# A change to a kernel

A Trainium2 kernel in Tile. Each change is traced through the code before it is run; then its result is given, and at the end why.

## The inputs

From the reference program:

~~~python
kernel_name = 'mk_adj_preln_d4_adj_128_24b017'
~~~

The reference program's inputs, by name, type and shape:

~~~text
x: float32 [2708, 128]
adj: float32 [2708, 2708]
L0_gnn_W1: float32 [128, 128]
L0_gnn_b1: float32 [128]
L0_gnn_W2: float32 [128, 128]
L0_gnn_b2: float32 [128]
L1_gnn_W: float32 [128, 128]
L1_gnn_a: float32 [1, 256]
L2_gnn_W_self: float32 [128, 128]
L2_gnn_W_neigh: float32 [128, 128]
L3_gnn_kernel: float32 [128, 128]
L3_gnn_bias: float32 [128]
~~~

## The kernel

This version passes the check below. Parts that the changes do not touch are left out, as marked.

~~~python
from contextlib import ExitStack
import concourse.bass as bass
import concourse.tile as tile
from concourse import mybir
from concourse.masks import make_identity
from concourse._compat import with_exitstack
F32 = mybir.dt.float32
U32 = mybir.dt.uint32
BF16 = mybir.dt.bfloat16
AF = mybir.ActivationFunctionType
ALU = mybir.AluOpType
AX = mybir.AxisListType
PSUM = bass.MemoryType.PSUM
DRAM = bass.MemoryType.DRAM
P = 128
TOPK = 4
PER = P - 3
BIG = float(2**23)
@with_exitstack
def kernel_body(
    ctx: ExitStack,
    tc: tile.TileContext,
# ... lines 23 to 35 left out
):
    nc = tc.nc
    N, D = x.shape
    assert D == P
    T = -(-N // P)
    TAIL = N - (T - 1) * P
    KBS = [(k0, min(512, N - k0)) for k0 in range(0, N, 512)]
    NKB = len(KBS)
    GROUPS = [(t, min(t + 4, T)) for t in range(0, T, 4)]
    L0_RES = 5
    TAIL_RES = 6
    def width(t):
        return TAIL if t == T - 1 else P
    def cols(t):
        return slice(t * P, t * P + width(t))
    consts = ctx.enter_context(tc.tile_pool(name="consts", bufs=1))
    keep = ctx.enter_context(tc.tile_pool(name="keep", bufs=1))
    small = ctx.enter_context(tc.tile_pool(name="small", bufs=2))
    lay = ctx.enter_context(tc.tile_pool(name="lay", bufs=1))
    big_open = ExitStack()
    big = big_open.enter_context(tc.tile_pool(name="big", bufs=4))
    dram = ctx.enter_context(tc.tile_pool(name="dram", bufs=1, space=DRAM))
    ps_s = ctx.enter_context(tc.tile_pool(name="ps_s", bufs=2, space=PSUM))
    ps_a = ctx.enter_context(tc.tile_pool(name="ps_a", bufs=1, space=PSUM))
    def pin(ins):
        return tc.keep_in_program_order(ins)
    class Ordered:
        def __init__(self, engine):
            self.engine = engine
        def __getattr__(self, name):
            return lambda *a, **k: pin(getattr(self.engine, name)(*a, **k))
# ... lines 67 to 69 left out
    def tile_at(i):
        return pools.get("at", int)(i)
    def chunk(i):
        if i in resident:
            return resident[i]
        if i >= T - pools["n"]:
            c = resident[i] = pools["res"].tile([P, N + 1], F32, name=f"res{i}")
        else:
            c = big.tile([P, N + 1], F32, name="chunk", tag="big")
        t = tile_at(i)
        pin(nc.sync.dma_start(c[: width(t), :N], adjT[t * P : t * P + width(t), :]))
        if i == T - 1:
            pools["apart"] = True
        return c
    def last_rows():
        pools["apart"] = False
        for g in range(1, 4):
            pin(
                nc.sync.dma_start(
                    resident[T - 1][32 * g : 32 * g + TAIL, :N], adjT[(T - 1) * P :, :]
                )
            )
    def spread(y, queue):
        for g in range(1, 4):
            queue.dma_start(y[32 * g : 32 * g + TAIL, T - 1, :], y[:TAIL, T - 1, :])
    COLS = [(0, 2), (2, 4), (4, 8), (8, 12), (12, 16), (16, 20), (20, T)]
    HELD = 29
    AGAIN = 12
    LAST_ROWS = 16
    BANKWISE = 18
    rows_open = ExitStack()
    l0 = ExitStack()
    kept = l0.enter_context(tc.tile_pool(name="l0_kept", bufs=1))
    first_pass = ExitStack()
    blocks = first_pass.enter_context(tc.tile_pool(name="blocks", bufs=1, side="right"))
    held = blocks.tile([P, HELD, 512], F32, name="held")
    tail = blocks.tile([P, N], F32, name="tail")
    xs = keep.tile([P, T, D], F32, name="xs")
    nc.vector.memset(xs[:, T - 1, :], 0.0)
    def load_x(t0, t1):
        pin(
            nc.sync.dma_start(
                xs[:, t0:t1, :], x[t0 * P : t1 * P, :].rearrange("(t p) f -> p t f", p=P)
            )
        )
# ... lines 115 to 117 left out
    def take(i, b):
        if i < BANKWISE and free_late and not (b == 1 and len(free) > T - 1 - BANKWISE):
            return free_late.pop(0)
        return free.pop(0)
    def give(i, b):
        box, k = places.pop((i, b))
        (free if box is held else free_late).append((box, k))
# ... lines 125 to 146 left out
    def load_uppers(c):
        t0, t1 = COLS[c]
        e = t1 * P
        for i in range(t0, min(t1, T - 1)):
            r = slice(i * P, (i + 1) * P)
            if i < LAST_ROWS:
                u = uppers[i] = big.tile([P, N + 1], F32, name="upper", tag="big")
# ... lines 154 to 157 left out
            if i == LAST_ROWS:
                uppers["last"] = big.tile([P, N + 1], F32, name="upper", tag="big")
# ... lines 160 to 163 left out
    def load_tail(g):
        pin(nc.sync.dma_start(tail[32 * g : 32 * g + TAIL, :], adjT[(T - 1) * P :, :]))
# ... lines 166 to 172 left out
    ident = consts.tile([P, P], F32, name="ident")
    make_identity(nc, ident)
    ones = consts.tile([P, P], F32, name="ones")
    nc.vector.memset(ones, 1.0)
    ln_eps = consts.tile([P, 1], F32, name="ln_eps")
    nc.vector.memset(ln_eps, 1e-5)
    d2_eps = consts.tile([P, 1], F32, name="d2_eps")
    nc.vector.memset(d2_eps, 1e-10)
    def load_w(name, w):
        t = consts.tile([P, P], F32, name=name)
        nc.gpsimd.dma_start(t, w)
        return t
    def load_b(name, b):
        t = consts.tile([P, P], F32, name=name)
        nc.gpsimd.dma_start(t, bass.AP(tensor=b.tensor, offset=b.offset, ap=[[0, P], [1, P]]))
        return t
# ... lines 189 to 193 left out
    a_nat = consts.tile([P, 2], F32, name="a_nat")
# ... lines 195 to 198 left out
    ident_b = consts.tile([P, P], BF16, name="ident_b")
    nc.vector.tensor_copy(ident_b, ident)
    ones_b = consts.tile([P, P], BF16, name="ones_b")
    nc.vector.memset(ones_b, 1.0)
    behind = consts.tile([P, T], F32, name="behind")
    nc.gpsimd.iota(behind, [[-P, T]], base=N, channel_multiplier=-1, allow_small_or_imprecise_dtypes=True)
    forty = consts.tile([P, 1], F32, name="forty")
    nc.vector.memset(forty, 40.0)
    above = consts.tile([P, P], BF16, name="above")
# ... lines 208 to 211 left out
    DUP = slice(P, P + 3)
    at_place = consts.tile([P, P + 3], F32, name="at_place")
# ... lines 214 to 217 left out
    at_tile = consts.tile([P, T], F32, name="at_tile")
    nc.gpsimd.iota(at_tile, [[1, T]], base=0, channel_multiplier=0, allow_small_or_imprecise_dtypes=True)
    own_id = consts.tile([P, T], F32, name="own_id")
    nc.gpsimd.iota(own_id, [[0, T]], base=0, channel_multiplier=1, allow_small_or_imprecise_dtypes=True)
    vals = consts.tile([P, 5, T], BF16, name="vals")
    nc.vector.tensor_copy(vals[:, 0, :], own_id)
    nc.vector.tensor_copy(vals[:, 1, :], at_tile)
    empty = consts.tile([P, 5, T], BF16, name="empty")
# ... lines 226 to 238 left out
    source = consts.tile([P, 2], F32, name="source")
# ... lines 240 to 243 left out
    LAST = -(-(N - (T - 1) * PER + 4) // 16) * 16
    HALF = KBS[NKB // 2][0]
    table = dram.tile([P * (T - 1) + LAST, N], F32, name="table")
    knot_at = dram.tile([T * PER, 1], F32, name="knot_at")
    turn = [0]
    def evacuate(dst, src):
        turn[0] ^= 1
        if turn[0]:
            nc.vector.tensor_copy(dst, src)
        else:
            nc.scalar.copy(dst, src)
    def acc(b):
        return ps_a.tile([P, 512], F32, name=f"acc{b}")
    def warm(p, n):
        for _ in range(n):
            pin(
                nc.tensor.matmul(
                    p, ident_b, ident_b[:, None, :].to_broadcast([P, 4, P]), start=True, stop=True
                )
            )
    def span(g):
        return slice(GROUPS[g][0] * P, min(GROUPS[g][1] * P, N))
    def layernorm_relu(dst, g):
        t0, t1 = GROUPS[g]
        n = t1 - t0
        st = small.tile([P, 4, 6], F32, name="ln_st")
        mv = small.tile([P, 4, 2], F32, name="ln_mv")
        rs = small.tile([P, 4], F32, name="ln_rs")
        for t in range(t0, t1):
            nc.vector.bn_stats(st[:, t - t0, :], xs[:, t, :])
            nc.vector.bn_aggr(mv[:, t - t0, :], st[:, t - t0, :])
        root = nc.scalar.activation(rs[:, :n], mv[:, :n, 1], AF.Sqrt, bias=ln_eps)
        nc.vector.reciprocal(rs[:, :n], rs[:, :n])
        nm = small.tile([P, 4], F32, name="ln_nm")
# ... lines 278 to 280 left out
        for t in range(t0, t1):
            o = t - t0
            nc.scalar.activation(
                dst[:, t, :],
                xs[:, t, :],
                AF.Relu,
                scale=rs[:, o : o + 1],
# ... lines 288 to 290 left out
    def scale_nodes(dst, src, v, t0, t1):
        nc.vector.tensor_tensor(
            dst[:, t0:t1, :],
            src[:, t0:t1, :],
            v[:, t0:t1, None].to_broadcast([P, t1 - t0, D]),
            ALU.mult,
        )
    def inv_sqrt(name, v):
        r = small.tile([P, T], F32, name=name + "_s")
        nc.scalar.activation(r, v, AF.Sqrt)
        d = keep.tile([P, T], F32, name=name)
        nc.vector.reciprocal(d, r)
        return d
    def transposed(dst, src, g, copy=evacuate):
        t0, t1 = GROUPS[g]
        p = ps_s.tile([P, 512], F32, name="ps")
        for t in range(t0, t1):
            o = (t - t0) * P
            nc.tensor.transpose(
                p[:, o : o + width(t)], src[: width(t), t, :], ident[: width(t), : width(t)]
            )
        copy(dst[:, span(g)], p[:, : span(g).stop - span(g).start])
    def node_product(srcT, w, g, use, behind=False):
        t0, t1 = GROUPS[g]
        p = ps_s.tile([P, 4, P], F32, name="ps")
        for t in range(t0, t1):
            if w is None:
                nc.tensor.transpose(p[: width(t), t - t0, :], srcT[:, cols(t)], ident)
            else:
                mm = nc.tensor.matmul(
                    p[: width(t), t - t0, :], srcT[:, cols(t)], w, start=True, stop=True
                )
                if behind and t == t0:
# ... lines 324 to 326 left out
    def aggregate(y, done, more=None, kept=0, back=1, first=1):
        out = [acc(b) for b in range(NKB)]
        last = T - pools["n"]
        def product(i, b):
            k0, n = KBS[b]
            r = slice(32 * (b % 4), 32 * (b % 4) + TAIL) if i == T - 1 else slice(0, P)
            nc.tensor.matmul(
                out[b][:, :n],
                y[r, tile_at(i), :],
                chunk(i)[r, k0 : k0 + n],
                start=(i == 0),
                stop=(i == T - 2),
            )
        for i in range(last):
            if more is not None:
                more(i)
            resident[i] = chunk(i)
            if i > 2 and T - 1 in resident and pools["apart"]:
                last_rows()
            for b in range(NKB):
                product(i, b)
            if i < last - kept:
                del resident[i]
            if i >= back and (i - back) % 2 == 0:
                absent = [j for j in range(last, T) if j not in resident]
                for j in absent[: first if i == back else 1]:
                    chunk(j)
        if more is not None:
            for i in range(last, T):
                more(i)
        for b in range(NKB):
            product(T - 1, b)
        for b in range(NKB):
            for i in range(last, T - 1):
                product(i, b)
            if b:
                done(b - 1, out)
        done(NKB - 1, out)
    NG = len(GROUPS)
    degs = keep.tile([P, T], F32, name="degs")
    nc.vector.memset(degs, 1.0)
    h0 = lay.tile([P, T, D], F32, name="h0", tag="Z")
    h0T = lay.tile([P, N], F32, name="h0T", tag="T")
    y1 = lay.tile([P, T, D], F32, name="y1", tag="Y")
    hw2 = lay.tile([P, T, D], F32, name="hw2", tag="H")
# ... lines 372 to 374 left out
    def normed0(g):
        t0, t1 = GROUPS[g]
        n = t1 - t0
        st = small.tile([P, 4, 6], F32, name="ln_st")
        mv = small.tile([P, 4, 2], F32, name="ln_mv")
        rs = small.tile([P, 4], F32, name="ln_rs")
        nm = small.tile([P, 4], F32, name="ln_nm")
        for o in range(n):
            dve.bn_stats(st[:, o, :], xs[:, t0 + o, :])
        for o in range(n):
            dve.bn_aggr(mv[:, o, :], st[:, o, :])
        act.activation(rs[:, :n], mv[:, :n, 1], AF.Sqrt, bias=ln_eps)
        scales0[g] = mv, rs, nm
    def relu0(g):
# ... lines 389 to 395 left out
        for o in range(n):
            act.activation(
                h0[:, t0 + o, :],
                xs[:, t0 + o, :],
                AF.Relu,
                scale=rs[:, o : o + 1],
                bias=nm[:, o : o + 1],
            )
    def turned0(g):
        t0, t1 = GROUPS[g]
        p = acc(g % 2)
        for t in range(t0, t1):
            o = (t - t0) * P
            pe.transpose(
                p[:, o : o + width(t)], h0[: width(t), t, :], ident[: width(t), : width(t)]
            )
        return p
    def weighted0(g):
        t0, t1 = GROUPS[g]
        for x_, (dst, w) in enumerate(((y1, w1), (hw2, w2))):
            p = acc(2 + 2 * x_ + g % 2)
            for t in range(t0, t1):
                o = (t - t0) * P
                pe.matmul(p[: width(t), o : o + P], h0T[:, cols(t)], w, start=True, stop=True)
            for a, e, n in ((t0, min(t1, T - 1), P), (max(t0, T - 1), t1, TAIL)):
                if a < e:
# ... lines 422 to 425 left out
    quarters = consts.tile([P, 1], F32, name="quarters")
    nc.vector.tensor_reduce(
        quarters, ident.rearrange("p (q r) -> p r q", r=32)[:, 0:1, :], AX.X, ALU.add
    )
    totals = lay.tile([P, N], F32, name="totals", tag="U")
    dinv = keep.tile([P, T], F32, name="dinv")
    root = small.tile([P, T], F32, name="dinv_s")
    sums = {}
    SUMMED = 3
    def ones_sum(c, i):
        if c not in sums:
            sums[c] = ps_s.tile([P, 512], F32, name="ps")
# ... lines 438 to 447 left out
        pe.matmul(
            sums[c][g : g + 32, : e - o], ones[:w, :32], v, start=(i < 4), stop=(i + 4 >= T)
        )
    def finish(c):
        t0, t1 = COLS[c]
        p = ps_s.tile([P, 512], F32, name="ps")
# ... lines 454 to 456 left out
        for t in range(t0, t1):
            w = width(t)
            rhs = quarters if c in sums else ones[:, 0:1]
            pe.matmul(
                p[:w, t - t0 : t - t0 + 1], totals[:, cols(t)], rhs, start=True, stop=True
            )
        e = min(t1, T - 1)
# ... lines 464 to 473 left out
        if t1 == T:
            spread(y1, nc.gpsimd)
    def add(dst, src):
        dve.tensor_tensor(dst, dst, src, ALU.add)
# ... lines 478 to 490 left out
    def add_columns(c):
        t0, t1 = COLS[c]
        b, o = t0 // 4, P * (t0 % 4)
        e = min(t1 * P, N)
        for i in range(t0, T - 1):
            box, k = places[i, b]
            add(totals[:, t0 * P : e], box[:, k, o : o + e - t0 * P])
# ... lines 498 to 548 left out
    for n_, tag in enumerate("ZT"):
        more = lay.tile([P, 5, 512], F32, name=f"more{n_}", tag=tag)
        free_late.extend((more, k) for k in range(5))
    AHEAD = {0: 2, 1: 2, 2: 3, 3: 4, 4: 4}
    for c in range(len(COLS) - 2):
# ... lines 554 to 562 left out
        if c == 4:
            dve.tensor_tensor(xs, xs, b2[:, None, :].to_broadcast([P, T, D]), ALU.add)
        steps = [(i, b) for i in range(t0, t1) for b in range(NKB)]
        for x_, (i, b) in enumerate(steps):
# ... lines 567 to 591 left out
    uT = lay.tile([P, N], F32, name="u1T", tag="U")
    z = lay.tile([P, T, D], F32, name="z", tag="Z")
    zT = lay.tile([P, N], F32, name="zT", tag="T")
    sq = keep.tile([P, T, 1], F32, name="sq")
    parts = [kept.tile([P, 4, 4, 32], BF16, name=f"parts{i}") for i in range(2)]
    for v in parts:
        nc.vector.memset(v, 0.0)
    rest = kept.tile([P, T, 2], F32, name="rest")
    sq_rows = kept.tile([P, N], BF16, name="sq_rows")
    nc.vector.memset(z[:, T - 1, :], 0.0)
    def make_z(t, p):
        w = width(t)
        nc.vector.scalar_tensor_tensor(
            z[:w, t, :], p, dinv[:w, t : t + 1], b1[:w, :], op0=ALU.mult, op1=ALU.add
        )
    def z_natural(g):
        t0, t1 = GROUPS[g]
        p = ps_s.tile([P, 4, P], F32, name="ps")
        for t in range(t0, t1):
            pe.transpose(p[: width(t), t - t0, :], uT[:, cols(t)], ident)
        for t in range(t0, t1):
            make_z(t, p[: width(t), t - t0, :])
        zv = z[:, t0:t1, :]
        nc.vector.scalar_tensor_tensor(zv, zv, 0.1, zv, op0=ALU.mult, op1=ALU.max)
        for t in range(t0, t1):
            junk = small.tile([P, D], F32, name="junk")
            nc.scalar.activation(junk, z[:, t, :], AF.Square, accum_out=sq[:, t, :])
    def z_turned(g):
        t0, t1 = GROUPS[g]
        p = ps_s.tile([P, 512], F32, name="ps")
# ... lines 622 to 631 left out
        def four(v):
            return v.to_broadcast([P, n, 4])
        nc.vector.tensor_scalar(b0, four(r0), -0.5, None, op0=ALU.mult)
        nc.vector.scalar_tensor_tensor(
            r1, r0, -0.5, part[:, :n, 0, 0:1], op0=ALU.mult, op1=ALU.subtract
        )
        nc.vector.tensor_copy(b1_, four(r1))
        nc.vector.tensor_tensor(r2, r1, part[:, :n, 0, 1:2], ALU.subtract)
        nc.vector.tensor_copy(b2_, four(r2))
    def z_rows(g):
# ... lines 642 to 644 left out
        for t in range(t0, t1):
            o = (t - t0) * P
            w = width(t)
            pe.matmul(
                p[:, o : o + w],
                part[:w, t - t0].rearrange("p g c -> p (g c)"),
                ident_b[:w, :w],
                start=True,
                stop=True,
            )
        evacuate(sq_rows[:, span(g)], p[:, : span(g).stop - span(g).start])
    BANKS = (NKB - 1, *range(NKB - 1))
# ... lines 657 to 667 left out
    res_rows = rows_open.enter_context(tc.tile_pool(name="rows", bufs=1, side="right"))
    res = l0.enter_context(tc.tile_pool(name="l0_res", bufs=1))
    FRONT = 8
    pools.update(
        res=res_rows, n=L0_RES, at=lambda i: i if i == T - 1 else (i + FRONT) % (T - 1)
    )
    for i in (T - 2, T - 1):
        chunk(i)
    last_rows()
    top_v = res.tile([P, T, 8], F32, name="top_v")
    top_i = res.tile([P, T, 8], U32, name="top_i")
    LATE = T - 5
    strips = []
    nc.vector.memset(top_v[:, T - 1, :], 0.0)
    def strip(t):
        if t in (LATE, T - 2, T - 1):
            i = T - L0_RES + (LATE, T - 2, T - 1).index(t)
            return res_rows.tile([P, N + 1], F32, name=f"strip{t}", tag=f"res{i}")[:, :N]
        if t > LATE:
            return lay.tile([P, N], F32, name=f"strip{t}", tag="UZ"[t - LATE - 1])
        return big.tile([P, N + 1], F32, name="strip", tag="big")[:, :N]
    for t in range(T):
# ... lines 690 to 692 left out
        for bs in (range(4), range(4, NKB)):
            for b in bs:
                k0, n = KBS[b]
                mm = nc.tensor.matmul(
                    zz[b][:w, :n], zT[:, cols(t)], zT[:, k0 : k0 + n], start=True, stop=False
                )
                if t == 1 and b == 0:
                    pin(mm)
            for b in bs:
                k0, n = KBS[b]
                g = 32 * (b % 4)
                nc.tensor.matmul(
                    zz[b][:w, :n],
                    ones_b[g : g + 3, :w],
                    sq_rows[g : g + 3, k0 : k0 + n],
                    start=False,
                    stop=True,
                )
                copied = nc.scalar.copy(s[:w, k0 : k0 + n], zz[b][:w, :n])
# ... lines 712 to 715 left out
        if t == 4:
            with tc.issue_after(copied.ins):
                nc.scalar.preload_act_table_set("natural_log_exp_and_others")
    near_u = res.tile([P, T, TOPK], U32, name="near_u")
    near_t = small.tile([P, T, TOPK], U32, name="near_t")
    def row_numbers(w, t0, t1):
        i, q, u = (v[:w, t0:t1, :TOPK] for v in (top_i, near_t, near_u))
        nc.vector.tensor_scalar(q, i, 7, None, op0=ALU.logical_shift_right)
        nc.vector.tensor_scalar(u, i, 127, None, op0=ALU.bitwise_and)
        nc.vector.scalar_tensor_tensor(u, u, float(T), q, op0=ALU.mult, op1=ALU.add)
    def find_last(t):
        w = width(t)
        pin(nc.vector.max_index(top_i[:w, t, :], top_v[:w, t, :], strips[t][:w, :]))
    sim = res.tile([P, T, TOPK], F32, name="sim")
    pin(
        nc.vector.scalar_tensor_tensor(
            sim, top_v[:, :, :TOPK], -2.0, sq.to_broadcast([P, T, TOPK]), op0=ALU.mult, op1=ALU.add
        )
    )
    pin(nc.vector.tensor_scalar(sim, sim, 0.0, None, op0=ALU.max))
# ... lines 736 to 739 left out
    deg2 = small.tile([P, T, 1], F32, name="deg2")
    pin(nc.vector.tensor_reduce(deg2, sim, AX.X, ALU.add))
    deg2s = small.tile([P, T], F32, name="deg2s")
    pin(nc.vector.tensor_tensor(deg2s, deg2[:, :, 0], degs, ALU.add))
    dinv2 = keep.tile([P, T], F32, name="dinv2")
# ... lines 745 to 747 left out
    y2 = lay.tile([P, T, D], F32, name="y2", tag="Y")
    ydr = dram.tile([P * T, D], F32, name="ydr")
    for i in range(4):
        resident[i] = chunk(i)
    for t0, t1 in ((FRONT, 15), (15, T), (0, FRONT)):
        for t in range(t0, t1):
            if t % 5 in (1, 3):
                nc.scalar.mul(y2[:, t, :], hw2[:, t, :], dinv2[:, t : t + 1])
            else:
                nc.vector.tensor_scalar(
                    y2[:, t, :], hw2[:, t, :], dinv2[:, t : t + 1], None, op0=ALU.mult
                )
        pin(
            nc.sync.dma_start(
                ydr.rearrange("(p t) f -> p t f", t=T)[:, t0:t1, :], y2[:, t0:t1, :]
            )
        )
    for t in range(LATE, T):
        find_last(t)
    wgT = consts.tile([P, P], F32, name="wgT")
    wga = consts.tile([P, 2], F32, name="wga")
    rep = consts.tile([P, P], F32, name="rep")
    wrow = consts.tile([P, P], F32, name="wrow")
    p = ps_s.tile([P, 512], F32, name="ps")
    pin(nc.tensor.transpose(p[:, :P], wg, ident))
    nc.vector.tensor_copy(wgT, p[:, :P])
    p = ps_s.tile([P, 512], F32, name="ps")
    nc.tensor.matmul(p[:, :2], wgT, a_nat, start=True, stop=True)
    nc.vector.tensor_copy(wga, p[:, :2])
    nc.vector.tensor_scalar(rep, ones, wga[:, 1:2], None, op0=ALU.mult)
    nc.tensor.matmul(
        p[:, P : 2 * P], wga[:, 1:2].to_broadcast([P, P]), ident, start=True, stop=True
    )
    nc.vector.tensor_copy(wrow, p[:, P : 2 * P])
    row_numbers(P, LATE, T - 1)
    row_numbers(TAIL, T - 1, T)
    simd = res.tile([P, T, TOPK], F32, name="simd")
    nc.vector.tensor_tensor(
        simd, sim, dinv2[:, :, None].to_broadcast([P, T, TOPK]), ALU.mult
    )
    near_p = res.tile([P, 1], U32, name="near_p")
    simd_p = res.tile([P, 1], F32, name="simd_p")
    nc.vector.memset(near_p, 0)
    nc.vector.memset(simd_p, 0.0)
    for k in range(TOPK):
        for dst, src in ((near_p, near_u), (simd_p, simd)):
            nc.scalar.dma_start(dst[32 * k : 32 * k + TAIL, :], src[:TAIL, T - 1, k : k + 1])
    four_w = res.tile([P, 32], F32, name="four_w")
    nc.vector.tensor_tensor(four_w, ident[:, 0:32], ident[:, 32:64], ALU.add)
    nc.vector.tensor_tensor(four_w, four_w, ident[:, 64:96], ALU.add)
    nc.vector.tensor_tensor(four_w, four_w, ident[:, 96:128], ALU.add)
    space = res.tile([P, P], BF16, name="space")
    def gathered(idx):
        g = res.tile([P, D], F32, name="gath", bufs=22)
        pin(
            nc.gpsimd.indirect_dma_start(
                out=g[: idx.shape[0], :],
                out_offset=None,
                in_=ydr[:, :],
                in_offset=bass.IndirectOffsetOnAxis(ap=idx, axis=0),
            )
        )
        pin(nc.gpsimd.memset(space, 0.0))
        return g
    def add_near(t, engine=nc.vector):
        for k in range(TOPK):
            g = gathered(near_u[:, t, k : k + 1])
            engine.scalar_tensor_tensor(
                xs[:, t, :],
                g,
                simd[:, t, k : k + 1],
                xs[:, t, :],
                op0=ALU.mult,
                op1=ALU.add,
            )
            engine = nc.vector if engine is nc.vector else dve
    def vec(name, n=T, dt=F32):
        return keep.tile([P, n], dt, name=name)
    u2T = lay.tile([P, N], F32, name="u2T", tag="U")
    h1 = lay.tile([P, T, D], F32, name="h1", tag="H")
    hT = lay.tile([P, N], F32, name="h1T", tag="T")
    row_all = lay.tile([P, N], F32, name="row_all", tag="Z")
# ... lines 830 to 833 left out
    def turned_h(g, p):
        t0, t1 = GROUPS[g]
        for t in range(t0, t1):
            o = (t - t0) * P
            nc.tensor.transpose(
                p[:, o : o + width(t)], h1[: width(t), t, :], ident[: width(t), : width(t)]
            )
    def copy_h(g, p):
        act.copy(hT[:, span(g)], p[:, : span(g).stop - span(g).start])
    turned, stats = {}, {}
    def turned_u(g, s2, engine):
        k0, n = KBS[g]
        t0, t1 = GROUPS[g]
        act.copy(u2T[:, k0 : k0 + n], s2[:, :n])
        p = turned[g] = ps_s.tile([P, 4, P], F32, name="ps")
        for t in range(t0, t1):
            engine.transpose(p[: width(t), t - t0, :], u2T[:, cols(t)], ident)
        stats[g] = tuple(
            small.tile([P, 4, *n], F32, name="ln_" + name)
            for name, n in (("st", (6,)), ("mv", (2,)), ("rs", ()), ("nm", ()))
        )
    def x1(g):
        for t in range(*GROUPS[g]):
            w = width(t)
            dve.scalar_tensor_tensor(
                xs[:w, t, :],
                turned[g][:w, t - GROUPS[g][0], :],
                dinv2[:w, t : t + 1],
                xs[:w, t, :],
                op0=ALU.mult,
                op1=ALU.add,
            )
    def moments(*tiles):
        for t in tiles:
            dve.bn_stats(stats[t // 4][0][:, t % 4, :], xs[:, t, :])
        for t in tiles:
            dve.bn_aggr(stats[t // 4][1][:, t % 4, :], stats[t // 4][0][:, t % 4, :])
    def roots(g):
        _, mv, rs, _ = stats[g]
        n = GROUPS[g][1] - GROUPS[g][0]
        act.activation(rs[:, :n], mv[:, :n, 1], AF.Ln, bias=ln_eps)
        act.activation(rs[:, :n], rs[:, :n], AF.Exp, scale=-0.5)
    def scales(g):
        _, mv, rs, nm = stats[g]
        n = GROUPS[g][1] - GROUPS[g][0]
        dve.scalar_tensor_tensor(
            nm[:, :n], mv[:, :n, 0], -1.0, rs[:, :n], op0=ALU.mult, op1=ALU.mult
        )
    def normed(*tiles):
        for t in tiles:
            _, _, rs, nm = stats[t // 4]
            o = t % 4
            act.activation(
                h1[:, t, :],
                xs[:, t, :],
                AF.Relu,
                scale=rs[:, o : o + 1],
                bias=nm[:, o : o + 1],
            )
    def terms_row(g, p, engine=nc.tensor):
        k0, n = KBS[g]
        engine.matmul(p[:, :n], rep, hT[:, k0 : k0 + n], start=True, stop=True)
        act.copy(row_all[:, k0 : k0 + n], p[:, :n])
    def terms_turned(g):
        if not r_ps:
            r_ps.append(acc(0))
        for t in range(*GROUPS[g]):
            nc.tensor.transpose(
                r_ps[0][: width(t), t : t + 1], row_all[:1, cols(t)], ident[:1, :1]
            )
    c_ps = []
    CC = 64
    def column_terms(g):
        for t in range(*GROUPS[g]):
            pin(
                nc.tensor.matmul(
                    c_ps[0][: width(t), CC + t : CC + t + 1], hT[:, cols(t)], wga[:, 0:1], start=True, stop=True
                )
            )
# ... lines 913 to 916 left out
    def done_l0(g, s2):
        turned_u(g, s2[g], nc.tensor if g < E4 else pe)
        if g >= E4:
            return
# ... lines 921 to 924 left out
        if g == E3:
            last_turn.append(acc(1))
            turned_h(g - 1, last_turn[0])
            dve.tensor_reduce(top_a, r_ps[0][:, 256:384], AX.X, ALU.max)
            dve.tensor_scalar(w_a, r_nat[:, :FRONT], top_a, None, op0=ALU.subtract)
            return
        if g:
            p = ps_s.tile([P, 512], F32, name="ps")
# ... lines 933 to 935 left out
        if g:
            terms_row(g - 1, ps_s.tile([P, 512], F32, name="ps"))
# ... lines 938 to 940 left out
            r_ = slice(*GROUPS[g - 1])
            dve.tensor_copy(r_nat[:, r_], r_ps[0][:, r_])
        if g == 2:
            dve.tensor_reduce(hi_a, r_nat[:, :FRONT], AX.X, ALU.max)
            nc.tensor.matmul(
                r_ps[0][:, 256:384], hi_a.to_broadcast([P, P]), ident, start=True, stop=True
            )
        for t in late[g]:
            add_near(t, dve)
    for t in range(15):
        add_near(t)
    aggregate(y2, done_l0, lambda i: spread(y2, nc.sync) if i == 4 else None, kept=4, back=5)
    near_late = {
        t: [gathered(near_u[:, t, k : k + 1]) for k in range(TOPK)] for t in (T - 3, T - 2)
    }
    last_four = gathered(near_p)
    def natural(*tiles):
        for t in tiles:
            w = width(t)
            prod = res.tile([P, D], F32, name="prod", bufs=2)
            dve.scalar_tensor_tensor(
                prod[:w, :],
                h1[:w, t, :],
                1.0,
                wrow[:w, :],
                op0=ALU.mult,
                op1=ALU.mult,
                accum_out=r_nat[:w, t : t + 1],
            )
    def rows_of(g, p):
        t0, t1 = GROUPS[g]
        for t in range(t0, t1):
            w = width(t)
            o = (t - t0) * P
            pe.transpose(
                p[:, o : o + w], r_nat[:w, t : t + 1].to_broadcast([w, P]), ident[:w, :w]
            )
    def as_row(g, p):
        k0, n = KBS[g]
        act.copy(row_all[:, k0 : k0 + n], p[:, :n])
    def turn_h(g, p):
        t0, t1 = GROUPS[g]
        for t in range(t0, t1):
            o = (t - t0) * P
            pe.transpose(
                p[:, o : o + width(t)], h1[: width(t), t, :], ident[: width(t), : width(t)]
            )
    later = vec("later")
    mask0 = keep.tile([P, N], BF16, name="mask0", tag="own")
    rank, tile_of, at_of = vec("rank"), vec("tile_of"), vec("at_of")
    nc.gpsimd.memset(later[:, T - 1 :], 0.0)
    nc.gpsimd.memset(rank[:, T - 1 :], 0.0)
    hi, rmax, part = vec("hi", 1), vec("rmax", 1), vec("part", 1)
    r_n, w_n = vec("r_n"), vec("w_n")
    sp = acc(4)
    LIST = 5 * T
    q0, e4, e5 = KBS[E3][0], range(*GROUPS[E4]), range(*GROUPS[E5])
    copy_h(E3 - 1, last_turn[0])
    roots(E3)
    act.activation(w_a, w_a, AF.Exp, scale=0.01)
    x1(E4)
    x1(E5)
    for g, k in zip(near_late[T - 2], range(TOPK)):
        pin(nc.gpsimd.tensor_scalar(g, g, simd[:, T - 2, k : k + 1], None, op0=ALU.mult))
        pin(nc.gpsimd.tensor_tensor(xs[:, T - 2, :], g, xs[:, T - 2, :], ALU.add))
    scales(E3)
    terms_row(E3 - 1, acc(5), pe)
    normed(*range(*GROUPS[E3]))
    for k in range(TOPK):
        dve.scalar_tensor_tensor(
            xs[:, T - 3, :],
            near_late[T - 3][k],
            simd[:, T - 3, k : k + 1],
            xs[:, T - 3, :],
            op0=ALU.mult,
            op1=ALU.add,
        )
    dve.tensor_scalar(four_w, four_w, simd_p, None, op0=ALU.mult)
    moments(*e4)
    roots(E4)
    c_ps.append(acc(3))
    tot = [acc(1), acc(2)]
    QUARTER = N // 4
    SPLIT = QUARTER // 2
    assert N % 4 == 0
    row_turn = [0]
    def rowtile(name):
        i = row_turn[0]
        row_turn[0] = (i + 1) % L0_RES
        return res_rows.tile([P, N + 1], F32, name=name, tag=f"res{T - L0_RES + i}")
# ... lines 1031 to 1036 left out
    def total_chunk(t):
# ... lines 1038 to 1040 left out
        if n < 2 or n == len(loads) - 2:
            tag = "YU"[n == 1]
            c = lay.tile([P, N], F32, name="chunk" + tag, tag=tag)
        elif n < 6:
            c = big.tile([P, N + 1], F32, name="chunk", tag="big")
# ... lines 1046 to 1052 left out
    def totals(n):
        for x_ in range(so_far[0], so_far[0] + n):
# ... lines 1055 to 1071 left out
            if x_ == FRONT - 1:
                tots.append(keep.tile([P, QUARTER], F32, name="tots", tag="own"))
# ... lines 1074 to 1079 left out
    pe.matmul(
        sp[:, :LIST], ident_b, empty.rearrange("p v t -> p (v t)"), start=True, stop=False
    )
    near_p4 = ps_s.tile([P, 512], F32, name="ps")
    rows_p = ps_s.tile([P, 512], F32, name="ps")
# ... lines 1085 to 1099 left out
    dve.tensor_copy(r_nat[:, r_], r_ps[0][:, r_])
    pe.matmul(near_p4[:TAIL, :P], four_w[:, :TAIL], last_four, start=True, stop=True)
    dve.tensor_tensor(xs[:TAIL, T - 1, :], xs[:TAIL, T - 1, :], near_p4[:TAIL, :P], ALU.add)
    moments(T - 1)
    moments(T - 2)
# ... lines 1105 to 1110 left out
    rows_p = ps_s.tile([P, 512], F32, name="ps")
    rows_of(E4, rows_p)
    as_row(E4, rows_p)
    rows_p = ps_s.tile([P, 512], F32, name="ps")
    rows_of(E5, rows_p)
    dve.tensor_reduce(hi, r_nat, AX.X, ALU.max)
    as_row(E5, rows_p)
    pe.matmul(r_ps[0][:, 384:512], hi.to_broadcast([P, P]), ident, start=True, stop=True)
    rows_p = acc(5)
    turn_h(E4, rows_p)
    copy_h(E4, rows_p)
    totals(1)
    dve.tensor_reduce(rmax, r_ps[0][:, 384:512], AX.X, ALU.max)
    dve.tensor_scalar(mask0[:, q0:], row_all[:, q0:], r_nat[:, 0:1], None, op0=ALU.is_le)
    dve.tensor_scalar(r_n, r_nat, rmax, None, op0=ALU.subtract)
    act.activation(w_n, r_n, AF.Exp, scale=0.01)
    dve.tensor_tensor(part, top_a, rmax, ALU.subtract)
    act.activation(part, part, AF.Exp, scale=0.01)
    rows_p = acc(5)
# ... lines 1130 to 1134 left out
    flags = l1.enter_context(tc.tile_pool(name="l1_flags", bufs=3))
    spare = l1.enter_context(tc.tile_pool(name="l1_spare", bufs=1))
    cnt = [ps_s.tile([P, 512], F32, name="ps") for _ in range(2)]
    lists = lay.tile([P, 2 * N], BF16, name="lists", tag="H")
    seen = lists[:, :N]
    SUMMED_HERE = (2, T - 3, T - 2)
    own_later = {t: vec(f"own_later{t}", 1) for t in SUMMED_HERE}
    masks = {}
    def mask(t):
# ... lines 1144 to 1149 left out
        mk = masks[t] = flags.tile([P, N], BF16, name="mask")
# ... lines 1151 to 1169 left out
    def summed(t):
        w, a = width(t), t * P
        if t not in SUMMED_HERE:
            act.activation(
                seen[:w, a:], masks[t][:w, a:], AF.Copy, accum_out=later[:w, t : t + 1]
            )
# ... lines 1176 to 1191 left out
    def count_row(b):
        n = KBS[b][1]
        g = 32 * (b % 4)
        row = count_rows[b] = spare.tile([1, 512], F32, name="row")
        act.copy(row[:, :n], cnt[b // 4][g : g + 1, :n])
    def count_turn(b):
        row = count_rows.pop(b)
        for t in range(*GROUPS[b]):
            o = (t - GROUPS[b][0]) * P
            pe.transpose(
                c_ps[0][: width(t), CC + 32 + t : CC + 33 + t], row[:, o : o + width(t)], ident[:1, :1]
            )
    def ranked(b):
# ... lines 1205 to 1210 left out
        dve.tensor_tensor(
            later[:, t0:t1], later[:, t0:t1], behind[:, t0:t1], ALU.subtract
        )
        for c0, c1, w in ((t0, min(t1, T - 1), P), (max(t0, T - 1), t1, TAIL)):
            if c0 < c1:
                dve.tensor_tensor(
                    rank[:w, c0:c1], c_ps[0][:w, CC + 32 + c0 : CC + 32 + c1], later[:w, c0:c1], ALU.subtract
                )
    boxes = {}
    def box(first, n, made):
        for i in range(n):
            boxes[first + i] = made, i
    def in_spare(first):
        box(
            first,
            8,
            (
                spare.tile([P, 8, T], BF16, name="in_tile"),
                spare.tile([P, 8, P + 3], BF16, name="in_place"),
                spare.tile([P, 5, 8, T], BF16, name="in_tile_v"),
            ),
        )
    def in_lists(first, n):
        o = N
        made = []
        for shape, size in (("(i t) -> i t", n * T), ("(i t) -> i t", n * (P + 3)), ("(v i t) -> v i t", 5 * n * T)):
            kw = dict(i=n) if shape[1] == "i" else dict(v=5, i=n)
            made.append(lists[:, o : o + size].rearrange("p " + shape.replace("-> ", "-> p "), **kw))
            o += size
        assert o <= 2 * N
        box(first, n, made)
    def listed(t0, t1):
# ... lines 1243 to 1249 left out
        dve.tensor_tensor(
            ta[:, i : i + n, :],
            at_tile[:, None, :].to_broadcast([P, n, T]),
            a_[:, :, None].to_broadcast([P, n, T]),
            ALU.is_equal,
        )
        dve.tensor_tensor(
            pl[:, i : i + n, :],
            at_place[:, None, :].to_broadcast([P, n, P + 3]),
            m_[:, :, None].to_broadcast([P, n, P + 3]),
            ALU.is_equal,
        )
        dve.tensor_tensor(
# ... lines 1263 to 1284 left out
    def column_max():
        dve.tensor_copy(c_nat[:, : T - 1], c_ps[0][:, CC : CC + T - 1])
        dve.tensor_copy(c_nat[:TAIL, T - 1 :], c_ps[0][:TAIL, CC + T - 1 : CC + T])
        dve.tensor_reduce(c_hi, c_nat, AX.X, ALU.max)
        pe.matmul(
            c_ps[0][:, 256:384], c_hi.to_broadcast([P, P]), ident, start=True, stop=True
        )
    def node_terms():
        dve.tensor_reduce(cmax, c_ps[0][:, 256:384], AX.X, ALU.max)
        dve.tensor_scalar(cmx, cmax, rmax, -1.0, op0=ALU.add, op1=ALU.mult)
        pin(nc.gpsimd.tensor_scalar(c_n, c_nat, rmax, None, op0=ALU.add))
        pin(nc.gpsimd.tensor_scalar(hb, c_n, 0.0, -0.495, op0=ALU.max, op1=ALU.mult))
        act.activation(s_n, c_n, AF.Exp, scale=0.99)
        act.activation(sig, hb, AF.Exp)
    def split_terms():
        parts_of_r = keep.tile([P, 2, T], F32, name="parts_of_r")
        pin(nc.gpsimd.tensor_copy(vals[:, 2, :], r_n))
        pin(nc.gpsimd.tensor_tensor(parts_of_r[:, 0, :], r_n, vals[:, 2, :], ALU.subtract))
        pin(nc.gpsimd.tensor_copy(vals[:, 3, :], parts_of_r[:, 0, :]))
        pin(nc.gpsimd.tensor_tensor(parts_of_r[:, 1, :], parts_of_r[:, 0, :], vals[:, 3, :], ALU.subtract))
        pin(nc.gpsimd.tensor_copy(vals[:, 4, :], parts_of_r[:, 1, :]))
    TOTALS = {2: 2, 10: 2, **{t: 1 for t in (0, 1, 4, 5, 6, 7, 8, 9, 12, 13, 14, 16, 18)}}
    for t in range(T):
# ... lines 1308 to 1344 left out
    sg = lay.tile([P, N], BF16, name="sg", tag="H")
    signs = vec("signs")
    nc.vector.memset(signs[:, T - 1 :], 0.0)
    def signs_of(t):
        w = width(t)
        pin(
            nc.scalar.activation(
                sg[:w, :],
                row_all[:w, :],
                AF.Sign,
                bias=c_nat[:w, t : t + 1],
                accum_out=signs[:w, t : t + 1],
            )
        )
    src_u, rs = vec("src_u", dt=U32), vec("rs")
    ids = vec("ids")
    dve.tensor_copy(ids, sp[:, :T])
# ... lines 1362 to 1368 left out
    def fetch(t):
        m = moving[t] = big.tile([P, N + 1], F32, name="mov", tag="big")
        for c in (slice(0, HALF), slice(HALF, N)) if t == 0 else (slice(0, N),):
            pin(
                nc.gpsimd.indirect_dma_start(
                    out=m[:, c],
                    out_offset=None,
# ... lines 1376 to 1396 left out
    wt = lay.tile([P, T, P], F32, name="wt", tag="U")
    nc.vector.tensor_copy(wt[:, :, 0], pw)
    nc.vector.tensor_copy(wt[:, :, 1], nw)
    below = spare.tile([P, 4, P], F32, name="below", tag="below")
# ... lines 1401 to 1403 left out
    def weights(g, p=None):
        t0, t1 = GROUPS[g]
        p = ps_s.tile([P, 512], F32, name="ps") if p is None else p
        for t in range(t0, t1):
            o = (t - t0) * P
            pe.matmul(
                p[:, o : o + P], kn[:, t : t + 1].to_broadcast([P, P]), ident, start=True, stop=True
            )
        for t in range(t0, t1):
# ... lines 1413 to 1427 left out
    xw = lay.tile([P, T, D], F32, name="xw", tag="Y")
    def weighted(g):
        t0, t1 = GROUPS[g]
        p = ps_s.tile([P, 4, P], F32, name="ps")
        for t in range(t0, t1):
            pe.matmul(p[: width(t), t - t0, :], hT[:, cols(t)], wg, start=True, stop=True)
        for a_, e_, n in ((t0, min(t1, T - 1), P), (max(t0, T - 1), t1, TAIL)):
            if a_ < e_:
                dve.tensor_copy(xw[:n, a_:e_, :], p[:n, a_ - t0 : e_ - t0, :])
    at_row = keep.tile([T, PER], F32, name="at_row")
# ... lines 1438 to 1443 left out
    around = keep.tile([P, T, 2], F32, name="around")
    dve.memset(around, 1.0)
    def row_places(t0, t1):
        q_, a_ = q[:, t0:t1], ahead_of[:, t0:t1]
        dve.tensor_scalar(q_, signs[:, t0:t1], 0.5, N / 2 - 0.25, op0=ALU.mult, op1=ALU.add)
        dve.tensor_scalar(q_, q_, BIG, None, op0=ALU.add)
        dve.tensor_scalar(q_, q_, -BIG, None, op0=ALU.add)
        dve.tensor_copy(knot_u[:, t0:t1], q_)
        dve.tensor_scalar(a_, q_, PER // 2 + 1.0, 1.0 / PER, op0=ALU.add, op1=ALU.mult)
        dve.tensor_scalar(a_, a_, BIG, None, op0=ALU.add)
        dve.tensor_scalar(a_, a_, -BIG, None, op0=ALU.add)
        dve.scalar_tensor_tensor(q_, a_, 3.0, q_, op0=ALU.mult, op1=ALU.add)
        dve.tensor_scalar(pair_u[:, t0:t1], q_, -1.0, None, op0=ALU.add)
    def knots_around(t):
        w = width(t)
        pin(
            nc.gpsimd.indirect_dma_start(
                out=around[:w, t, :],
                out_offset=None,
                in_=knot_at[:, :],
                in_offset=bass.IndirectOffsetOnAxis(ap=knot_u[:w, t : t + 1], axis=0),
            )
        )
# ... lines 1467 to 1500 left out
    BATCHES = {5: (0, 8), 12: (8, 16), 18: (16, T)}
# ... lines 1502 to 1538 left out
    big = ctx.enter_context(tc.tile_pool(name="big", bufs=5))
    between = ExitStack()
    pairs = between.enter_context(tc.tile_pool(name="pairs", bufs=3, side="right"))
    pools.clear()
    pools.update(n=TAIL_RES)
    py = [acc(b) for b in range(NKB)]
    rows, attention = {}, {}
    def gather(t):
        w = width(t)
        r = rows[t] = pairs.tile([P, 2, N], F32, name="pair", tag="pair")
        pin(
            nc.gpsimd.indirect_dma_start(
                out=r[:w].rearrange("p a n -> p (a n)"),
                out_offset=None,
                in_=table[:, :],
                in_offset=bass.IndirectOffsetOnAxis(ap=pair_u[:w, t : t + 1], axis=0),
            )
        )
    ORDER = [0, T - 1, *range(1, T - 1)]
    def cuts(t):
        if t == T - 2:
            return [slice(0, 1024), slice(1024, 2048), slice(2048, N)]
        return [slice(0, N)]
    def divided(t):
        w = width(t)
        r = rows.pop(t)
        at = attention[t] = big.tile([P, N + 1], F32, name="att", tag="big")
        for c in cuts(t):
            dve.scalar_tensor_tensor(
                at[:w, c], r[:w, 0, c], kap[:w, t : t + 1], r[:w, 1, c], op0=ALU.mult, op1=ALU.add
            )
    def inverted(t):
        w = width(t)
        at = attention[t]
        for c in cuts(t):
            act.activation(at[:w, c], at[:w, c], AF.Ln, scale=sca[:w, t : t + 1])
            act.activation(at[:w, c], at[:w, c], AF.Exp, scale=-1.0, bias=hb40[:w, t : t + 1])
    def limited(t):
        w = width(t)
        for c in cuts(t):
            dve.scalar_tensor_tensor(
                attention[t][:w, c],
                row_all[:w, c],
                inv_s[:w, t : t + 1],
                attention[t][:w, c],
                op0=ALU.max,
                op1=ALU.mult,
            )
    def weighed(t):
        w = width(t)
        at = attention.pop(t)
        for b, (k0, n) in enumerate(KBS):
            pe.matmul(
                py[b][:, :n],
                xw[:w, t, :],
                at[:w, k0 : k0 + n],
                start=(t == ORDER[0]),
                stop=(t == ORDER[-1]),
            )
# ... lines 1598 to 1616 left out
    pools.update(res=tl.enter_context(tc.tile_pool(name="t_res", bufs=1)))
    yT = lay.tile([P, N], F32, name="yT", tag="U")
    attended = lay.tile([P, T, D], F32, name="attended", tag="Y")
    for b, (k0, n) in enumerate(KBS):
        evacuate(yT[:, k0 : k0 + n], py[b][:, :n])
    def attend(t, p):
        w = width(t)
        nc.vector.tensor_scalar(attended[:w, t, :], p, wk[:w, t : t + 1], None, op0=ALU.mult)
        if t == T - 1:
            spread(attended, nc.gpsimd)
    def ahead(step, lead):
        def more(i):
            if i == 0:
                for g in range(min(lead + 1, NG)):
                    step(g)
            elif i % 4 == 0 and i // 4 + lead < NG:
                step(i // 4 + lead)
        return more
    rdeg = keep.tile([P, T], F32, name="rdeg")
    nc.vector.tensor_scalar(rdeg, degs, 1.0, None, op0=ALU.max)
    nc.vector.reciprocal(rdeg, rdeg)
    u3T = lay.tile([P, N], F32, name="u3T", tag="U")
    h2 = lay.tile([P, T, D], F32, name="h2", tag="H")
    h2T = lay.tile([P, N], F32, name="h2T", tag="T")
    def add_x(t, p):
        w = width(t)
        nc.vector.tensor_tensor(xs[:w, t, :], p, xs[:w, t, :], ALU.add)
    def to_h2(g, s3):
        k0, n = KBS[g]
        evacuate(u3T[:, k0 : k0 + n], s3[g][:, :n])
        node_product(u3T, None, g, add_x)
        layernorm_relu(h2, g)
        if g == NG - 1:
            spread(h2, nc.gpsimd)
# ... lines 1651 to 1653 left out
    def own(i):
        if i % 2 == 0 and 4 <= i < 4 + 2 * NG:
            g = (i - 4) // 2
            transposed(h2T, h2, g)
            node_product(h2T, ws, g, add_x)
    u4T = lay.tile([P, N], F32, name="u4T", tag="U")
    h3 = lay.tile([P, T, D], F32, name="h3", tag="Y")
    def add_l2(t, p):
        w = width(t)
        nc.vector.scalar_tensor_tensor(
            xs[:w, t, :], p, rdeg[:w, t : t + 1], xs[:w, t, :], op0=ALU.mult, op1=ALU.add
        )
    def to_h3(g, s4):
        k0, n = KBS[g]
        evacuate(u4T[:, k0 : k0 + n], s4[g][:, :n])
        node_product(u4T, wn, g, add_l2)
        layernorm_relu(h3, g)
        if g == NG - 1:
            spread(h3, nc.gpsimd)
    aggregate(h2, to_h3, own)
    u5T = lay.tile([P, N], F32, name="u5T", tag="Z")
    def add_l3(t, p):
        w = width(t)
        r = small.tile([P, D], F32, name="l3")
# ... lines 1678 to 1689 left out
    def to_out(g, s5):
        k0, n = KBS[g]
        evacuate(u5T[:, k0 : k0 + n], s5[g][:, :n])
        node_product(u5T, w3, g, add_l3)
    aggregate(h3, to_out)
_INS = [
# ... lines 1696 to 1708 left out
def kernel(**inputs):
# ... lines 1710 to 1716 left out
    for name in _INS:
# ... lines 1718 to 1720 left out
        args.append(
            nc.dram_tensor(
# ... lines 1723 to 1725 left out
    o = nc.dram_tensor(
# ... lines 1727 to 1733 left out
~~~

## The check

Each version is built for the chip and then run in the instruction-level simulator with its race detector on. The run must end, and the outputs must be finite and agree with the reference within bounds. A version can fail by a data race, a semaphore race, a deadlock, NaN or inf, wrong values, a read of memory that it has not written, or a refusal by the build. The simulator fills memory that was never written with NaN and refuses most reads of bytes that still belong to an earlier tile. Tile gives a tile its slot at its first write; tiles of one tag take their slots in the order in which the code first writes them, while other ready work may be reordered; a deadlock over slots is found when the kernel is built. The race detector takes semaphore waits and drains, with what follows from them, as order. Queue order serves between TensorE's matmuls and transposes, except in the row-tile case below; on another engine it does not order a compute instruction's write after an earlier compute instruction's read, whatever the distance. It also counts as data races, when nothing orders them, two engines on one PSUM bank and 32-partition quadrant, reads included; two matmuls from different row tiles of one tiling mode into one bank and quadrant; and two Pool instructions in which different Q7 cores both read or both write the same 16 partitions, the cores being counted from each operand's start partition. A wait on an engine's compute instruction covers its earlier compute instructions. Most reads of SBUF or PSUM bytes last written under another tensor's name are refused, padding included.

## Change 1, to the kernel above

~~~diff
--- before.py
+++ after.py
@@ -676,6 +676,8 @@
     last_rows()
     top_v = res.tile([P, T, 8], F32, name="top_v")
     top_i = res.tile([P, T, 8], U32, name="top_i")
+    own_row = res.tile([P, T], U32, name="own_row")
+    nc.gpsimd.iota(own_row, [[1, T]], base=0, channel_multiplier=T)
     LATE = T - 5
     strips = []
     nc.vector.memset(top_v[:, T - 1, :], 0.0)
@@ -796,9 +798,21 @@
     nc.vector.tensor_tensor(four_w, ident[:, 0:32], ident[:, 32:64], ALU.add)
     nc.vector.tensor_tensor(four_w, four_w, ident[:, 64:96], ALU.add)
     nc.vector.tensor_tensor(four_w, four_w, ident[:, 96:128], ALU.add)
-    space = res.tile([P, P], BF16, name="space")
-    def gathered(idx):
-        g = res.tile([P, D], F32, name="gath", bufs=22)
+    ALL = P * (T - 1)
+    is_own = res.tile([P, T], F32, name="is_own")
+    owns = res.tile([P, 1], F32, name="owns")
+    own_all = res.tile([1, 1], U32, name="own_all")
+    nc.vector.tensor_tensor(is_own, near_u[:, :, 0], own_row, ALU.is_equal)
+    nc.vector.tensor_reduce(owns, is_own[:, : T - 1], AX.X, ALU.add)
+    p = ps_s.tile([P, 512], F32, name="ps")
+    nc.tensor.matmul(p[:1, :1], owns, ones[:, 0:1], start=True, stop=True)
+    nc.vector.tensor_copy(own_all, p[:1, :1])
+    own_w = res.tile([P, T], F32, name="own_w")
+    other_w = res.tile([P, T], F32, name="other_w")
+    nc.vector.tensor_tensor(own_w, simd[:, :, 0], is_own, ALU.mult)
+    nc.vector.tensor_tensor(other_w, simd[:, :, 0], own_w, ALU.subtract)
+    def gathered(idx, name="gath", bufs=22):
+        g = res.tile([P, D], F32, name=name, bufs=bufs)
         pin(
             nc.gpsimd.indirect_dma_start(
                 out=g[: idx.shape[0], :],
@@ -807,10 +821,13 @@
                 in_offset=bass.IndirectOffsetOnAxis(ap=idx, axis=0),
             )
         )
-        pin(nc.gpsimd.memset(space, 0.0))
         return g
+    def add_own(t):
+        nc.vector.scalar_tensor_tensor(
+            xs[:, t, :], y2[:, t, :], own_w[:, t : t + 1], xs[:, t, :], op0=ALU.mult, op1=ALU.add
+        )
     def add_near(t, engine=nc.vector):
-        for k in range(TOPK):
+        for k in range(1, TOPK):
             g = gathered(near_u[:, t, k : k + 1])
             engine.scalar_tensor_tensor(
                 xs[:, t, :],
@@ -947,11 +964,25 @@
             )
         for t in late[g]:
             add_near(t, dve)
+    for t in range(T - 1):
+        add_own(t)
     for t in range(15):
         add_near(t)
+    found = nc.values_load(
+        own_all,
+        engines=[mybir.EngineType.Pool, mybir.EngineType.DVE],
+        min_val=0,
+        max_val=ALL,
+    )
+    with tc.If(found < ALL):
+        for t in range(T - 1):
+            g = gathered(near_u[:, t, 0:1], "other", 1)
+            nc.vector.scalar_tensor_tensor(
+                xs[:, t, :], g, other_w[:, t : t + 1], xs[:, t, :], op0=ALU.mult, op1=ALU.add
+            )
     aggregate(y2, done_l0, lambda i: spread(y2, nc.sync) if i == 4 else None, kept=4, back=5)
     near_late = {
-        t: [gathered(near_u[:, t, k : k + 1]) for k in range(TOPK)] for t in (T - 3, T - 2)
+        t: [gathered(near_u[:, t, k : k + 1]) for k in range(1, TOPK)] for t in (T - 3, T - 2)
     }
     last_four = gathered(near_p)
     def natural(*tiles):
@@ -1000,16 +1031,16 @@
     act.activation(w_a, w_a, AF.Exp, scale=0.01)
     x1(E4)
     x1(E5)
-    for g, k in zip(near_late[T - 2], range(TOPK)):
+    for g, k in zip(near_late[T - 2], range(1, TOPK)):
         pin(nc.gpsimd.tensor_scalar(g, g, simd[:, T - 2, k : k + 1], None, op0=ALU.mult))
         pin(nc.gpsimd.tensor_tensor(xs[:, T - 2, :], g, xs[:, T - 2, :], ALU.add))
     scales(E3)
     terms_row(E3 - 1, acc(5), pe)
     normed(*range(*GROUPS[E3]))
-    for k in range(TOPK):
+    for k in range(1, TOPK):
         dve.scalar_tensor_tensor(
             xs[:, T - 3, :],
-            near_late[T - 3][k],
+            near_late[T - 3][k - 1],
             simd[:, T - 3, k : k + 1],
             xs[:, T - 3, :],
             op0=ALU.mult,
~~~

### Trace

1. Hunks in order.
- Hunk 1: new tile `own_row` [P, T] U32 in `res`, written by a Pool `iota`.
- Hunk 2: `space` goes. New tiles `is_own`, `owns`, `own_all`, `own_w`, `other_w`; one more `ps` tile, a [1,1] matmul; `gathered` takes `name` and `bufs`.
- Hunk 3: the Pool memset after each gather goes; `add_own` reads `y2` and updates `xs`; `add_near` starts at k = 1.
- Hunk 4: `add_own` for t < T-1; `values_load` on Pool and DVE; a `tc.If` with gathers into tag "other", one slot; `near_late` holds three gathers per tile.
- Hunk 5: the late loops run k = 1..3.

2. Sizes. `cuts` splits at 2048 and then runs to N; `COLS` ends with (20, T); `BANKS`, `acc(5)` and `range(4, NKB)` fit NKB = 6. `spread` places TAIL rows at 32·g, so TAIL ≤ 32. `late[g]`, T-3 and T-2 follow the first 15 tiles. N itself is 2708, by the printed shape of `x`. T lies between 21 and 24, and the tail tile T-1 has fewer than 128 rows in every case.

3. Is `own_row` the number that `near_u` holds for a node's own row? The iota gives p·T + t. `row_numbers` forms `u = (i & 127) * T + (i >> 7)`, which for node i = t·128 + p is p·T + t. `ydr` is viewed as `"(p t) f -> p t f"`, the same numbering. The arithmetic agrees. Values stay below 128·24, exact in the fp32 ALU. The iota is Pool-only on all 128 partitions from partition 0, so each core keeps its own 16 partitions.

4. Who writes `near_u[:, :, 0]` before `nc.vector.tensor_tensor(is_own, near_u[:, :, 0], own_row, ALU.is_equal)`? That read covers all 128 partitions and all T columns. The printed writer is `row_numbers(w, t0, t1)`, whose views are `v[:w, t0:t1, :TOPK]`. The calls:
- `row_numbers(P, LATE, T - 1)`: all partitions, tiles T-5..T-2.
- `row_numbers(TAIL, T - 1, T)`: partitions 0..TAIL-1 only, tile T-1.
- Tiles 0..LATE-1 are presumably covered in lines 736 to 739 or 745 to 747, which are left out.
So `near_u[TAIL:, T-1, :]` has no printed writer.

5. Is there a memset that fills the gap? For tail tiles the code clears what it reads whole: `memset(top_v[:, T - 1, :], 0.0)`, `memset(z[:, T - 1, :], 0.0)`, `memset(near_p, 0)`. `near_u` is declared at `near_u = res.tile([P, T, TOPK], U32, name="near_u")`, and the lines from there to `sim` are printed with no memset. `top_i` has none either, and `find_last` writes `top_i[:w, t, :]`, which is why the tail call is limited to TAIL rows. Earlier readers of the tail column stayed inside: `src[:TAIL, T - 1, k : k + 1]` in the scalar DMAs; `add_near` and `near_late` touch only full tiles, and the tail goes through `near_p`. Lines 736 to 739 and 745 to 747 are left out; they sit among the `sim` and `dinv2` steps. On the printed lines the new read reaches 128 - TAIL ≥ 96 partitions of `near_u[:, T-1, 0]` that were never written under that name.

6. What do those bytes hold? `res` (`l0_res`) is opened after the first pass: `kept` is opened on `l0` early, `res` only after lines 657 to 667. `held` alone is 29 × 512 × 4 = 59,392 bytes per partition on the right side, in `first_pass`; `res_rows` is also `side="right"`, while `res` takes the default side. The space under `res` is therefore either fresh or vacated by an earlier tile. The check lists both as a failure: a read of memory not written, or a read of bytes last written under another tensor's name. If fresh and merely filled with the NaN pattern, the U32 read converts to a large finite number, `is_equal` gives 0, and nothing spreads: `owns` reduces `is_own[:, : T - 1]` only, and column T-1 of `own_w`, `other_w` is never used. Whether those bytes are fresh depends on an address that the printed lines do not fix. With five [P, N+1] tiles in `res_rows` (about 53 KiB), `big` at four, `lay` at five tags, and the first-pass blocks having filled most of the rest, reuse of vacated bytes is the likelier case.

7. The count. `owns` [P,1] sums at most T-1 ones; `matmul(p[:1, :1], owns, ones[:, 0:1], start=True, stop=True)` gives the total ≤ ALL = 128·(T-1), exact in fp32. Operands are fp32 in SBUF, output in PSUM, one column. `tensor_copy(own_all, p[:1, :1])` reads exactly the written element, one PSUM input, U32 output in SBUF. The `ps` tag has two slots; the previous `p` is last read by `tensor_copy(wrow, ...)`, which depends on nothing later, so the slot frees without a cycle.

8. `own_w` and `other_w` read `simd[:, :, 0]` whole. `simd` is written whole from `sim` and `dinv2`, so these reads are covered. `own_w + other_w` equals the old weight, and in tiles 0..T-2 each node's k = 0 term is added once: through `add_own` when the nearest is itself, else in the `If`. With `found == ALL`, `other_w[:, :T-1]` is all zero and skipping is exact.

9. `add_own(t)` reads `y2[:, t, :]` for t < T-1, written on all partitions in the loop over `(FRONT, 15), (15, T), (0, FRONT)`. `spread(y2, ...)` writes only column T-1, so the two do not overlap. The additions into `xs` merely change order, a rounding matter.

10. Removed memset. `pin(nc.gpsimd.memset(space, 0.0))` stood after each gather on the Pool queue; `space` has no reader. Each gather's completion is still waited for by its consumer through the tile dependency on `g`. In hunk 5 the Pool pair `tensor_scalar(g, g, ...)` then `tensor_tensor(xs, g, xs)` starts at partition 0 on all operands, so cores do not cross. The memset's purpose is not stated in the printed lines; spacing of descriptor generation is a timing matter.

11. Slots of "gath", 22. Held late: 3 + 3 + 1 = 7, down from 9. No new slot wait. Tag "other" with one slot: gather t+1 waits for the DVE read of gather t, inside the `If`, a chain without a cycle. The `If` is scheduled as one unit; before it, `resident[0..3]` hold all four `big` slots and are read only in `aggregate`, after it, and nothing within the block asks for `big`. Open doubt: `pin` inside the `If`, and `values_load` naming two engines only; the Trainium skill does not say how the builder treats these, so no verdict rests there.

12. Indices in hunk 5: `near_late[T - 3][k - 1]` for k = 1..3 picks entries 0..2, gathered for k = 1..3; the `zip` pairs likewise. Space growth is a few hundred bytes plus 512 for "other", less 256 for `space`.

13. Weighing. Values, slots and ordering close. The fault that holds on every schedule is the whole-tile read of `near_u[:, :, 0]`, whose rows TAIL..127 of column T-1 `row_numbers(TAIL, T - 1, T)` leaves unwritten. A build refusal around the `If` would come earlier but is only possible. The forecast is a refused read of unwritten or foreign bytes at the `is_equal`, with a pass as the alternative if those bytes are tolerated.

Verdict before the run: it reads memory that it has not written, or goes out of bounds (chance of passing: 20 in 100).

### Result

The version read memory that it had not written, or went out of bounds.

~~~text
RuntimeError: Attempt to read data for sbuf tensor near_u_1639 (id: 143) accessed memory that's potentially conflicting with
  - held_84 (line 105, id: 6)
~~~

## Trying a fix

Steps 4 to 6 found it: the `is_equal` reads `near_u_1639` (id 143) in column T-1 beyond TAIL rows, in bytes last written as `held_84` (line 105, id 6). The comparison and both users of `is_own` need only T-1 columns.

~~~diff
--- before.py
+++ after.py
@@ -803,5 +803,7 @@
     owns = res.tile([P, 1], F32, name="owns")
     own_all = res.tile([1, 1], U32, name="own_all")
-    nc.vector.tensor_tensor(is_own, near_u[:, :, 0], own_row, ALU.is_equal)
+    nc.vector.tensor_tensor(
+        is_own[:, : T - 1], near_u[:, : T - 1, 0], own_row[:, : T - 1], ALU.is_equal
+    )
     nc.vector.tensor_reduce(owns, is_own[:, : T - 1], AX.X, ALU.add)
     p = ps_s.tile([P, 512], F32, name="ps")
@@ -810,6 +812,10 @@
     own_w = res.tile([P, T], F32, name="own_w")
     other_w = res.tile([P, T], F32, name="other_w")
-    nc.vector.tensor_tensor(own_w, simd[:, :, 0], is_own, ALU.mult)
-    nc.vector.tensor_tensor(other_w, simd[:, :, 0], own_w, ALU.subtract)
+    nc.vector.tensor_tensor(
+        own_w[:, : T - 1], simd[:, : T - 1, 0], is_own[:, : T - 1], ALU.mult
+    )
+    nc.vector.tensor_tensor(
+        other_w[:, : T - 1], simd[:, : T - 1, 0], own_w[:, : T - 1], ALU.subtract
+    )
     def gathered(idx, name="gath", bufs=22):
         g = res.tile([P, D], F32, name=name, bufs=bufs)
~~~

All three operations now stay in columns 0 to T-2, which are full tiles, and `owns`, `add_own` and the conditional loop read no further. The tail keeps its own path through `near_p`. No tile, slot or space total changes. The main remaining risk lies later in the run, where the first stop hid it: `values_load`, the `tc.If` with its pinned gathers, or a race once the Pool memsets are gone. A pass is more likely than not. Chance of passing: 72 in 100.

The patched version passed the check.

The run confirms that the refused read is gone and that nothing later in the check fails (the patched version was not run on a chip). The patch cures the fault, adds no order and keeps the whole change. It gives up only column T-1 of `is_own`, `own_w` and `other_w`, which nothing reads. By the code the second hunk follows from the first; neither was run alone. Clearing column T-1 of `near_u` before `row_numbers` fills it, as the code does for `near_p`, would be another way by the code; it was not run.

## Why change 1 failed

The check's rule decides: most reads of bytes last written under another tensor's name are refused, this one among them, whether or not the result is used. Before the change the printed readers kept clear of the gap: `src[:TAIL, T - 1, k : k + 1]`, and gathers of full tiles. By the code only the checker objects: `owns` reduced `is_own[:, : T - 1]`, and column T-1 of the two weight tiles has no use in the output (chip not run).

The trace in hindsight. Steps 4 and 5 decided it and hold. Step 6 called reuse of vacated bytes the likelier case, and the message bears that out; that `held` sits on the right while `res` takes the default side did not keep them apart. Steps 4 and 8 rested on left-out lines (the writers of tiles 0..LATE-1, `dinv2`). The doubt of step 11 is settled: the build accepted the `If`, `pin` and `values_load`, and the patched version keeps them; it also passes without the memset of step 10.

To carry over. When a change adds a read of a whole [P, T] slice of a tile that is filled tile by tile with a short tail, compare its partitions and columns with what each writer covers, even where the extra results are never used.
